# A change to a kernel

A Trainium2 kernel in raw Bass. Each change is traced through the code before it is run; then its result is given, and at the end why.

## The inputs

From the reference program:

~~~python
kernel_name = 'mk_gnn_ffn_d1_gnn_r32_cb6c92'
~~~

The reference program's inputs, by name, type and shape:

~~~text
x: float32 [3125, 256]
src: int32 [50000]
dst: int32 [50000]
edge_attr_64: float32 [50000, 64]
L0_gnn_W: float32 [256, 256]
L0_gnn_W_e: float32 [64, 256]
L0_gnn_att_src: float32 [8, 32]
L0_gnn_att_dst: float32 [8, 32]
L0_gnn_att_edge: float32 [8, 32]
L0_gnn_bias: float32 [256]
L0_gnn_gamma: float32 [256]
L0_gnn_beta: float32 [256]
L0_ffn_Wg: float32 [256, 8]
L0_ffn_bg: float32 [8]
L0_ffn_W1: float32 [8, 256, 1024]
L0_ffn_b1: float32 [8, 1024]
L0_ffn_W2: float32 [8, 1024, 256]
L0_ffn_b2: float32 [8, 256]
~~~

## The kernel

This version passes the check below. Parts that the changes do not touch are left out, as marked.

~~~python
import concourse.bass as bass
from concourse import mybir
from contextlib import ExitStack
F32 = mybir.dt.float32
BF16 = mybir.dt.bfloat16
I32 = mybir.dt.int32
U32 = mybir.dt.uint32
ALU = mybir.AluOpType
ACT = mybir.ActivationFunctionType
AX = mybir.AxisListType
ENG = mybir.EngineType
P = 128
BIG = 1.0e30
DMA = 16
class Step:
    def __init__(self, j, off):
        self.j, self.off, self.slot = j, off, off % 2
    def times(self, k, plus=0):
        return k * self.off + plus if self.j is None else self.j * (2 * k) + (k * self.off + plus)
    def uses(self, k):
        n = self.off // 2 + 1
        return k * n if self.j is None else self.j * k + k * n
    def next(self):
        return Step(self.j, self.off + 1)
class Counts:
# ... lines 26 to 30 left out
    def start(self, engine, which):
        for name in self.names[which]:
            engine.sem_inc(self.sems[name], 1)
    def wait(self, engine, name, value):
        engine.wait_ge(self.sems[name], value + 1)
def load_row(nc, engine, row, highest):
    return nc.values_load_multi_w_load_instructions(row, engines=[engine], min_val=0, max_val=highest)[1]
def two_step_loop(engine, steps, body):
    with engine.Fori(0, steps // 2) as j:
        body(Step(j, 0))
        body(Step(j, 1))
    if steps % 2:
        body(Step(None, steps - 1))
def build(nc, x, edges, edge_attr, W, W_e, att_src, att_dst, att_edge, g_bias, g_gamma, g_beta,
          Wg, bg, W1, b1, W2, b2, out):
    N, D = x.shape
    E, EDIM = edge_attr.shape
    HEADS, C = att_src.shape
    NX, _, HID = W1.shape
    KD = D // P
    KH = HID // P
    NT = -(-N // P)
    LAST = N - (NT - 1) * P
    CW = C + 1
    TW = HEADS * CW
# ... lines 56 to 62 stand in the diff
    SLOPE = 0.2
    assert GH == P and N > (NT - 1) * P and XS % 2 == 0
    table = nc.dram_tensor("node_table", (N, TW), F32).ap()
    slots_in = nc.dram_tensor("slots_in", ((XS + 2) * P, D), F32).ap()
    slots_out = nc.dram_tensor("slots_out", (XS * P, D), F32).ap()
    top = ExitStack()
# ... lines 69 to 74 left out
    with top:
        X = sb("X", [P, NT, D])
# ... lines 77 to 80 left out
        before = sb("before", [P, P])
# ... lines 82 to 84 left out
        iota_p = sb("iota_p", [P, 1])
# ... lines 86 to 88 left out
        eps = sb("eps", [P, 1])
# ... lines 90 to 98 left out
        with graph:
# ... lines 100 to 109 left out
            with prep:
# ... lines 111 to 128 left out
                first = ps("first", [P, GT])
# ... lines 130 to 157 left out
                with nc.Block() as block:
                    @block.sync
                    def _(sp):
                        sp.dma_start(dsti[:, :], edges[1, :].rearrange("(p f) -> p f", f=400)).then_inc(dst_in, DMA)
                        sp.wait_ge(consts, 1)
                        sp.dma_start(X[:, 0:NT - 1, :], x[0:(NT - 1) * P, :].rearrange("(t p) d -> p t d", p=P)
                                     ).then_inc(x_in, DMA)
                        sp.dma_start(X[0:LAST, NT - 1, :], x[(NT - 1) * P:N, :]).then_inc(x_in, DMA)
# ... lines 166 to 169 left out
                        for i in range(P // EDIM):
                            sp.dma_start(We[i * EDIM:(i + 1) * EDIM, :], W_e).then_inc(w_in, DMA)
# ... lines 172 to 174 left out
                        for t in range(NT):
                            rows = P if t < NT - 1 else LAST
                            sp.wait_ge(xp_copied, t + 1)
                            sp.dma_start(table[t * P:t * P + rows, :], TB[0:rows, t % 2, :]
                                         ).then_inc(table_out[t % 2], DMA)
                        for i in range(2):
                            sp.wait_ge(table_out[i], len(range(i, NT, 2)) * DMA)
                        sp.wait_ge(zero_set, 1)
# ... lines 183 to 188 left out
                        sp.wait_ge(zeros_out, -(-(XS + 2) // 8) * DMA)
# ... lines 190 to 213 left out
                    def _(dve):
# ... lines 215 to 224 left out
                        dve.sem_inc(counts_done, 1)
# ... lines 226 to 234 left out
                        for k in range(KD):
                            for i in range(2):
# ... lines 237 to 240 left out
                                link(nc.vector.tensor_reduce(dst, fold[:, i, k, :].rearrange("p (h c) -> p h c", c=C),
                                                             axis=AX.X, op=ALU.add))
                        link(nc.vector.tensor_tensor(fold[:, 2, 0, :], We[:, :], attb[:, 2, :], ALU.mult))
                        link(nc.vector.memset(We8[:, :, :], 0.0))
                        for i in range(P // EDIM):
                            half = slice(i * EDIM, (i + 1) * EDIM)
                            link(nc.vector.tensor_reduce(We8[half, i, :], fold[half, 2, 0, :].rearrange("p (h c) -> p h c", c=C),
                                                         axis=AX.X, op=ALU.add))
                        dve.sem_inc(folded, 1)
                        dve.wait_ge(std_done, 1)
                        link(nc.vector.reciprocal(rstd[:, :], rstd[:, :]))
                        for t in range(NT):
                            nc.vector.tensor_scalar(XN[:, t, :], X[:, t, :], mv[:, t, 0:1], rstd[:, t:t + 1],
                                                    ALU.subtract, ALU.mult).then_inc(xn_done, 1)
# ... lines 255 to 260 left out
                        dve.sem_inc(tiles_in, 1)
# ... lines 262 to 275 left out
                        dve.sem_inc(masks_done, 1)
# ... lines 277 to 300 left out
                    def _(act):
                        act.wait_ge(consts, 3)
                        act.wait_ge(var_done, 1)
                        nc.scalar.activation(rstd[:, :], mv[:, :, 1], ACT.Sqrt, bias=eps[:, :]).then_inc(std_done, 1)
                        for t in range(NT):
# ... lines 306 to 314 left out
                            nc.scalar.copy(TB[:, t % 2, :], pY[t % 2][:, 0:TW]).then_inc(xp_copied, 1)
# ... lines 316 to 345 left out
            with edge:
                es = lambda name, shape, dt=F32: sb(name, shape, dt, edge)
                two = range(2)
                SDi = [es(f"SDi{i}", [2 * G, P], I32) for i in two]
                SDf = es("SDf", [P, P])
                AT = es("AT", [P, G, EDIM])
                ATT = es("ATT", [P, G // 2, P])
                srcI = [es(f"srcI{i}", [P, G], I32) for i in two]
                dloc = es("dloc", [P, G])
                dst8 = es("dst8", [P, G, HEADS])
                OH = es("OH", [P, G, P])
                OHb = [es(f"OHb{i}", [P, G, P], BF16) for i in two]
                OHT = [es(f"OHT{i}", [P, G, P], BF16) for i in two]
                gath = [es(f"gath{i}", [P, G, TW]) for i in two]
# ... lines 360 to 367 left out
                endp = es("endp", [P, 4, G, HEADS], BF16)
# ... lines 369 to 371 left out
                penR = [es(f"penR{i}", [P, HEADS, G]) for i in two]
                mF = es("mF", [P, HEADS, G + 1])
                mR = es("mR", [P, HEADS, G])
                F = es("F", [P, HEADS, G + 1])
                R = es("R", [P, HEADS, G])
                M = es("M", [P, HEADS, G])
                Mp = es("Mp", [P, 3, HEADS, G], BF16)
                Mrest = es("Mrest", [P, HEADS, G])
# ... lines 380 to 385 stand in the diff
                pC = [pb(f"pC{i}", [P, 512], F32, edge) for i in two]
                es_ = lambda name: sem(name, edge)
                sd_landed = [es_(f"sd_landed{i}") for i in two]
                attr_landed = es_("attr_landed")
                g_landed = [es_(f"g_landed{i}") for i in two]
                S = Counts(es_,
                           sp="fetch_begun",
                           pool="gather_begun",
                           dve="init sd_taken src_ready dloc_ready dst_ready oh_ready dt_copied steps_done end_ready "
                               "pen_ready logit_sum alpha_ready scanned runend_ready end0_ready endr_ready end1_ready "
                               "ends_ready absent_ready mt_ready mr_ready f_done r_done max_ready mp0_ready mpr_ready "
                               "mp1_ready mp_ready diff_ready carry_ready sarg0_ready sarg_ready arg_ready weighted "
                               "acc_done rescaled",
                           act="turned_copied pens_ready oh_wide sc_ready ea_ready",
# ... lines 400 to 405 stand in the diff
                        def fetch(q, first):
                            rows = load_row(nc, ENG.SP, edge_row[0:1, bass.ds(q.times(G), G)], E - P)
                            if not first:
# ... lines 409 to 434 stand in the diff
                    def _(dve):
                        v = nc.vector
                        def when(name, value):
                            S.wait(dve, name, value)
                        S.start(dve, "dve")
                        v.memset(SDf[:, :], 0.0)
                        for i in two:
# ... lines 442 to 449 left out
                        def ids_to_float(q):
                            dve.wait_ge(sd_landed[q.slot], q.uses(G * DMA))
                            when("sd_turned", q.times(1))
                            v.tensor_copy(SDf[0:2 * G, :], SDi[q.slot][:, :]).then_inc(S["sd_taken"], 1)
                        def ids_by_edge(q):
                            when("sd_turned", q.times(1, 1))
                            ids = pA[q.slot][:, 0:2 * G].rearrange("p (t two) -> p t two", two=2)
                            v.tensor_copy(srcI[q.slot][:, :], ids[:, :, 0]).then_inc(S["src_ready"], 1)
                            v.tensor_tensor(dloc[:, :], ids[:, :, 1], geo[:, bass.ds(q.times(G), G)], ALU.subtract
# ... lines 459 to 591 stand in the diff
                            if not first:
# ... lines 593 to 629 stand in the diff
                        def when(name, value):
                            S.wait(pe, name, value)
                        def turn_ids(q):
                            when("sd_taken", q.times(1, 1))
                            nc.tensor.transpose(pA[q.slot][:, 0:P], SDf[:, :], ident[:, :]
                                                ).then_inc(S["sd_turned"], 1)
                        def fill(q, f, first):
                            if not (first and f < 2):
# ... lines 638 to 648 left out
                            last.then_inc(S["turned"], 1)
                        def turn_attr(q, first):
                            pe.wait_ge(attr_landed, q.times(G * DMA, G * DMA))
                            for f in range(2):
                                fill(q, f, first)
                        def turn_one_hot(q, first):
                            when("oh_ready", q.times(1, 1))
                            for f in range(2, FILLS):
                                fill(q, f, first)
                        def logits(q):
                            offs = load_row(nc, ENG.PE, ad_off[0:1, bass.ds(q.times(G), G)], (NT - 1) * HEADS)
                            when("dst_ready", q.times(1, 1))
                            when("turned_copied", q.times(FILLS, FILLS))
                            for t in range(0, G, 2):
                                nc.tensor.matmul(pA[q.slot][:, P + t * HEADS:P + (t + 2) * HEADS], ATT[:, t // 2, :],
                                                 We8[:, :, :].rearrange("p a h -> p (a h)"),
                                                 start=(t == 0), stop=False)
                            for t in range(G):
                                for i in range(3):
                                    last = nc.tensor.matmul(pA[q.slot][:, P + t * HEADS:P + (t + 1) * HEADS],
                                                            OHT[q.slot][:, t, :],
                                                            AD3[:, i, bass.ds(offs[t], HEADS)],
                                                            start=False, stop=(t == G - 1 and i == 2))
                            last.then_inc(S["logits_done"], 1)
# ... lines 673 to 691 stand in the diff
                                                 start=(t == 0), stop=False)
                                nc.tensor.matmul(m_out[:, 0, t, :], OHb[q.slot][:, t, :], endp[:, 1, t, :],
                                                 start=False, stop=False)
# ... lines 695 to 702 stand in the diff
                                                            OHT[q.slot][:, t, :], Mp[:, i, :, t],
# ... lines 704 to 724 stand in the diff
            ls = lambda name, shape, dt=F32: sb(name, shape, dt, late)
            b1_b = ls("b1_b", [P, NX * HID])
            b2_b = ls("b2_b", [P, NX * D])
            pos_i = ls("pos_i", [P, 2, NT], I32)
            w_top = ls("w_top", [P, 2, NT])
# ... lines 730 to 734 left out
            with route:
# ... lines 736 to 785 left out
                with nc.Block() as block:
                    @block.sync
                    def _(sp):
                        for b, a in ((bias_b, g_bias), (gamma_b, g_gamma), (beta_b, g_beta)):
                            sp.dma_start(b[:, :], a.partition_broadcast(P)).then_inc(affine_in, DMA)
                        sp.dma_start(Wg_s[:, :, :], Wg.rearrange("(k p) e -> p k e", p=P)).then_inc(gate_in, DMA)
                        sp.dma_start(bg_b[:, :], bg.partition_broadcast(P)).then_inc(gate_in, DMA)
# ... lines 793 to 797 left out
                    def _(pool):
# ... lines 799 to 806 left out
                        for t in range(NT):
                            for k in range(2):
                                nc.gpsimd.indirect_dma_start(
                                    out=slots_in[:, :],
                                    out_offset=bass.IndirectOffsetOnAxis(ap=pos_i[:, k, t:t + 1], axis=0),
# ... lines 812 to 815 left out
                    def _(dve):
# ... lines 817 to 823 left out
                        def norm_stats(done):
# ... lines 825 to 829 left out
                            last.then_inc(done, 1)
# ... lines 831 to 866 left out
                        for t in range(NT):
                            v.tensor_scalar(XN[:, t, :], Y[:, t, :], mv[:, t, 0:1], rstd[:, t:t + 1],
                                            ALU.subtract, ALU.mult).then_inc(z_done, 1)
# ... lines 870 to 902 left out
                        dve.sem_inc(sel_done, 1)
# ... lines 904 to 936 left out
                        dve.sem_inc(pos_done, 1)
# ... lines 938 to 961 left out
                    def _(act):
                        act.wait_ge(var1, 1)
                        nc.scalar.activation(rstd[:, :], mv[:, :, 1], ACT.Sqrt, bias=eps[:, :]).then_inc(std1, 1)
                        act.wait_ge(var2, 1)
                        nc.scalar.activation(rstd[:, :], mv[:, :, 1], ACT.Sqrt, bias=eps[:, :]).then_inc(std2, 1)
# ... lines 967 to 1000 left out
            with ffn:
                fs = lambda name, shape, dt=F32: sb(name, shape, dt, ffn)
                two = range(2)
# ... lines 1004 to 1020 left out
                with nc.Block() as block:
                    @block.sync
                    def _(sp):
                        def fetch(i, first):
                            row = sp.snap(i.times(P))
                            if not first:
                                T.wait(sp, "z_turned", i.times(1, -1))
                            sp.dma_start(Z[i.slot][:, :], slots_in[bass.ds(row, P), :]
                                         ).then_inc(z_landed[i.slot], DMA)
# ... lines 1030 to 1033 left out
                    def _(pool):
                        T.start(pool, "pool")
                        for e in range(2, NX):
                            done = pool.value_load(t_end[0:1, e - 2:e - 1], min_val=0, max_val=XS)
# ... lines 1038 to 1057 left out
                        def step(i):
                            if i.slot == 0:
                                nc.scalar.activation(warm[:, :], iota_p[:, :], ACT.Gelu)
                            T.wait(act, "h_turned", i.times(1, 1))
                            for k in two:
                                last = nc.scalar.copy(HT[i.slot][:, 4 * k:4 * k + 4, :],
                                                      pTh[k][:, :].rearrange("p (a b) -> p a b", b=P))
                            last.then_inc(T["h_copied"], 1)
                            gelu(i.next(), False)
                            store(i)
# ... lines 1068 to 1091 left out
                        def step(i):
                            off = dve.value_load(biases_flat[0:1, bass.ds(i.times(4, 1), 1)],
                                                 min_val=0, max_val=(NX - 1) * D)
                            bias(i.next(), False)
                            z_copy(i.next().next())
                            T.wait(dve, "down_done", i.times(1, 1))
                            dve.wait_ge(y_out[i.slot], i.uses(DMA))
                            v.tensor_tensor(Yo[i.slot][:, :], pY2[:, 0:D], b2_b[:, bass.ds(off, D)], ALU.add
                                            ).then_inc(T["y_ready"], 1)
# ... lines 1101 to 1212 left out
~~~

## The check

Each version is built for the chip and then run in the instruction-level simulator with its race detector on. The run must end, and the outputs must be finite and agree with the reference within bounds. A version can fail by a data race, a semaphore race, a deadlock, NaN or inf, wrong values, a read of memory that it has not written, or a refusal by the build. The simulator fills memory that was never written with NaN and refuses most reads of bytes that still belong to an earlier tile. The race detector takes semaphore waits and drains, with what follows from them, as order. Queue order serves between TensorE's matmuls and transposes, except in the row-tile case below; on another engine it does not order a compute instruction's write after an earlier compute instruction's read, whatever the distance. It also counts as data races, when nothing orders them, two engines on one PSUM bank and 32-partition quadrant, reads included; two matmuls from different row tiles of one tiling mode into one bank and quadrant; and two Pool instructions in which different Q7 cores both read or both write the same 16 partitions, the cores being counted from each operand's start partition. A wait on an engine's compute instruction covers its earlier compute instructions. Most reads of SBUF or PSUM bytes last written under another tensor's name are refused, padding included.

## Change 1, to the kernel above

~~~diff
--- before.py
+++ after.py
@@ -56,7 +56,7 @@
     G = 16
     GROUPS = -(-((E - 1) // P + 1 + NT) // G)
     TILES = GROUPS * G
-    GT = TILES + G
+    GT = TILES + 3 * G
     GH = G * HEADS
     XS = (2 * N + NX * (P - 1)) // P
     EPS = 1e-5
@@ -380,6 +380,7 @@
                 sarg = es("sarg", [P, HEADS])
                 sc = es("sc", [P, HEADS])
                 arg = es("arg", [P, G, HEADS])
+                warm_exp = es("warm_exp", [P, 1])
                 pA = [pb(f"pA{i}", [P, 512], F32, edge) for i in two]
                 pB = pb("pB", [P, 512], F32, edge)
                 pT = [pb(f"pT{i}", [P, 1024], BF16, edge) for i in two]
@@ -400,6 +401,7 @@
                            pe="sd_turned turned logits_done dt_turned alpha_turned ends_turned segmax_done "
                               "shift_done agg_done")
                 FILLS = 2 + 2
+                q0, q1, q2 = Step(None, 0), Step(None, 1), Step(None, 2)
                 with nc.Block() as block:
                     @block.sync
                     def _(sp):
@@ -409,26 +411,42 @@
                                 S.wait(sp, "turned", q.times(FILLS, 2 - FILLS))
                                 sp.sem_inc(S["fetch_begun"], 1)
                             for t in range(G):
-                                e0 = rows[t]
-                                sp.dma_start(SDi[q.slot][2 * t:2 * t + 2, :], edges[:, bass.ds(e0, P)]
+                                sp.dma_start(SDi[q.slot][2 * t:2 * t + 2, :], edges[:, bass.ds(rows[t], P)]
                                              ).then_inc(sd_landed[q.slot], DMA)
-                                sp.dma_start(AT[:, t, :], edge_attr[bass.ds(e0, P), :]
+                            for t in range(G):
+                                sp.dma_start(AT[:, t, :], edge_attr[bass.ds(rows[t], P), :]
                                              ).then_inc(attr_landed, DMA)
                         S.start(sp, "sp")
-                        fetch(Step(None, 0), True)
-                        two_step_loop(sp, GROUPS, lambda q: fetch(q.next(), False))
+                        fetch(q0, True)
+                        fetch(q1, False)
+                        fetch(q2, False)
+                        two_step_loop(sp, GROUPS, lambda q: fetch(q.next().next().next(), False))
+                        sp.wait_ge(attr_landed, (GROUPS + 3) * G * DMA)
+                        for i in two:
+                            sp.wait_ge(sd_landed[i], len(range(i, GROUPS + 3, 2)) * G * DMA)
                     @block.gpsimd
                     def _(pool):
-                        def gather(q):
+                        def gather(q, t):
+                            nc.gpsimd.indirect_dma_start(
+                                out=gath[q.slot][:, t, :], out_offset=None, in_=table[:, :],
+                                in_offset=bass.IndirectOffsetOnAxis(ap=srcI[q.slot][:, t:t + 1], axis=0),
+                            ).then_inc(g_landed[q.slot], DMA)
+                        def step(q):
+                            nx2 = q.next().next()
+                            S.wait(pool, "src_ready", nx2.times(1, 1))
+                            for t in range(0, G, 2):
+                                S.wait(pool, "agg_done", q.times(G, t + 2))
+                                pool.sem_inc(S["gather_begun"], 1)
+                                gather(nx2, t)
+                                gather(nx2, t + 1)
+                        S.start(pool, "pool")
+                        for q in (q0, q1):
                             S.wait(pool, "src_ready", q.times(1, 1))
-                            pool.sem_inc(S["gather_begun"], 1)
                             for t in range(G):
-                                nc.gpsimd.indirect_dma_start(
-                                    out=gath[q.slot][:, t, :], out_offset=None, in_=table[:, :],
-                                    in_offset=bass.IndirectOffsetOnAxis(ap=srcI[q.slot][:, t:t + 1], axis=0),
-                                ).then_inc(g_landed[q.slot], DMA)
-                        S.start(pool, "pool")
-                        two_step_loop(pool, GROUPS, gather)
+                                gather(q, t)
+                        two_step_loop(pool, GROUPS, step)
+                        for i in two:
+                            pool.wait_ge(g_landed[i], len(range(i, GROUPS + 2, 2)) * G * DMA)
                     def flat(a):
                         return a.rearrange("p a b -> p (a b)")
                     @block.vector
@@ -459,133 +477,211 @@
                                             ).then_inc(S["dloc_ready"], 1)
                             v.tensor_copy(dst8[:, :, :], ids[:, :, 1].unsqueeze(2).broadcast_to([P, G, HEADS])
                                           ).then_inc(S["dst_ready"], 1)
-                        def one_hot(q):
+                        def one_hot(q, first=False):
                             when("dloc_ready", q.times(1, 1))
+                            if not first:
+                                when("oh_wide", q.times(4, -4))
                             v.tensor_tensor(OHb[q.slot][:, :, :],
                                             iota_row[:, :].unsqueeze(1).broadcast_to([P, G, P]),
                                             dloc[:, :].unsqueeze(2).broadcast_to([P, G, P]), ALU.is_equal
                                             ).then_inc(S["oh_ready"], 1)
-                        def segments(q):
+                        def segments_turned(q):
                             when("dt_turned", q.times(1, 1))
                             v.tensor_copy(dT[:, :], pA[q.slot][:, P + GH:P + GH + P]
                                           ).then_inc(S["dt_copied"], 1)
+                        def segments_step(q):
                             when("dt_copied", q.times(1, 1))
                             v.tensor_tensor(step_[:, 1:P], dT[:, 1:P], dT[:, 0:P - 1], ALU.subtract
                                             ).then_inc(S["steps_done"], 1)
+                        def segments_marks(q):
                             when("steps_done", q.times(1, 1))
                             v.tensor_scalar(seg_end[q.slot][:, 0:P - 1], step_[:, 1:P], 0.0, None, ALU.not_equal
                                             ).then_inc(S["end_ready"], 1)
                             v.tensor_scalar(seg_pen[q.slot][:, 1:P], step_[:, 1:P], 0.0, -BIG, ALU.not_equal,
                                             ALU.mult).then_inc(S["pen_ready"], 1)
-                        def step(q):
-                            nx = q.next()
-                            done = q.times(1, 1)
+                        def logits_sum(q):
                             dve.wait_ge(g_landed[q.slot], q.uses(G * DMA))
-                            when("logits_done", done)
-                            g4 = gath[q.slot][:, :, :].rearrange("p t (h c) -> p t h c", c=CW)
+                            when("logits_done", q.times(1, 1))
                             v.tensor_tensor(al0[:, :, :], pA[q.slot][:, P:P + GH].rearrange(
-                                "p (t h) -> p t h", h=HEADS), g4[:, :, :, C], ALU.add).then_inc(S["logit_sum"], 1)
-                            ids_to_float(nx)
-                            when("logit_sum", done)
+                                "p (t h) -> p t h", h=HEADS), gath4[q.slot][:, :, :, C], ALU.add
+                                            ).then_inc(S["logit_sum"], 1)
+                        def leaky(q):
+                            when("logit_sum", q.times(1, 1))
                             v.scalar_tensor_tensor(al[:, :, :], al0[:, :, :], SLOPE, al0[:, :, :], ALU.mult, ALU.max
                                                    ).then_inc(S["alpha_ready"], 1)
-                            ids_by_edge(nx)
-                            when("alpha_turned", done)
-                            when("pen_ready", done)
+                        def scan_runs(q):
+                            when("alpha_turned", q.times(1, 1))
+                            when("pen_ready", q.times(1, 1))
                             v.tensor_tensor_scan(run[:, :], seg_pen[q.slot][:, :], pB[:, 0:P], -BIG, ALU.add, ALU.max
                                                  ).then_inc(S["scanned"], 1)
-                            when("scanned", done)
+                        def keep_ends(q):
+                            when("scanned", q.times(1, 1))
                             v.tensor_tensor(runend[:, :], run[:, :], seg_end[q.slot][:, :], ALU.mult
                                             ).then_inc(S["runend_ready"], 1)
-                            one_hot(nx)
-                            when("ends_turned", done)
-                            part = [endp[:, i, :, :].rearrange("p t h -> p (t h)") for i in range(4)]
+                        part = [endp[:, i, :, :].rearrange("p t h -> p (t h)") for i in range(4)]
+                        def end_part0(q):
+                            when("ends_turned", q.times(1, 1))
                             v.tensor_copy(part[0], pB[:, P:2 * P]).then_inc(S["end0_ready"], 1)
                             v.tensor_copy(part[3], pB[:, 2 * P:3 * P])
-                            when("end0_ready", done)
+                        def end_rest(q):
+                            when("end0_ready", q.times(1, 1))
                             v.tensor_tensor(rest[:, :], pB[:, P:2 * P], part[0], ALU.subtract
                                             ).then_inc(S["endr_ready"], 1)
-                            when("endr_ready", done)
+                        def end_part1(q):
+                            when("endr_ready", q.times(1, 1))
                             v.tensor_copy(part[1], rest[:, :]).then_inc(S["end1_ready"], 1)
-                            when("end1_ready", done)
+                        def end_part2(q):
+                            when("end1_ready", q.times(1, 1))
                             v.tensor_tensor(part[2], rest[:, :], part[1], ALU.subtract
                                             ).then_inc(S["ends_ready"], 1)
-                            when("segmax_done", done)
+                        def tile_absent(q):
+                            when("segmax_done", q.times(1, 1))
                             v.tensor_scalar(absent[:, :, :], pB[:, GH:2 * GH].rearrange("p (t h) -> p t h", h=HEADS),
                                             BIG, -BIG, ALU.mult, ALU.add).then_inc(S["absent_ready"], 1)
-                            when("absent_ready", done)
+                        def tile_max(q):
+                            when("absent_ready", q.times(1, 1))
                             when("carry_ready", q.times(1))
                             v.tensor_tensor(mF[:, :, 1:G + 1], pB[:, 0:GH].rearrange("p (t h) -> p h t", h=HEADS),
                                             absent[:, :, :].rearrange("p t h -> p h t"), ALU.add
                                             ).then_inc(S["mt_ready"], 1)
-                            when("mt_ready", done)
-                            when("pens_ready", done)
+                        def scan_forward(q):
+                            when("mt_ready", q.times(1, 1))
+                            when("pens_ready", q.times(1, 1))
                             v.tensor_copy(mR[:, :, :], mF[:, :, 1:G + 1]).then_inc(S["mr_ready"], 1)
                             v.tensor_tensor_scan(flat(F[:, :, :]), flat(penF[q.slot][:, :, :]), flat(mF[:, :, :]),
                                                  -BIG, ALU.add, ALU.max).then_inc(S["f_done"], 1)
-                            when("mr_ready", done)
+                        def scan_back(q):
+                            when("mr_ready", q.times(1, 1))
                             v.tensor_tensor_scan(flat(R[:, :, :])[:, ::-1], flat(penR[q.slot][:, :, :])[:, ::-1],
                                                  flat(mR[:, :, :])[:, ::-1], -BIG, ALU.add, ALU.max
                                                  ).then_inc(S["r_done"], 1)
-                            when("r_done", done)
-                            when("f_done", done)
+                        def bin_max(q):
+                            when("r_done", q.times(1, 1))
+                            when("f_done", q.times(1, 1))
                             v.tensor_tensor(M[:, :, :], F[:, :, 1:G + 1], R[:, :, :], ALU.max
                                             ).then_inc(S["max_ready"], 1)
-                            when("max_ready", done)
+                        def max_part0(q):
+                            when("max_ready", q.times(1, 1))
                             v.tensor_copy(Mp[:, 0, :, :], M[:, :, :]).then_inc(S["mp0_ready"], 1)
                             v.tensor_tensor(sarg[:, :], mF[:, :, 0], M[:, :, 0], ALU.subtract
                                             ).then_inc(S["sarg0_ready"], 1)
-                            when("mp0_ready", done)
+                        def max_rest(q):
+                            when("mp0_ready", q.times(1, 1))
                             v.tensor_tensor(Mrest[:, :, :], M[:, :, :], Mp[:, 0, :, :], ALU.subtract
                                             ).then_inc(S["mpr_ready"], 1)
-                            when("sarg0_ready", done)
+                            when("sarg0_ready", q.times(1, 1))
                             v.tensor_copy(mF[:, :, 0], M[:, :, G - 1]).then_inc(S["carry_ready"], 1)
-                            when("mpr_ready", done)
+                        def max_part1(q):
+                            when("mpr_ready", q.times(1, 1))
                             v.tensor_copy(Mp[:, 1, :, :], Mrest[:, :, :]).then_inc(S["mp1_ready"], 1)
-                            when("mp1_ready", done)
+                        def max_part2(q):
+                            when("mp1_ready", q.times(1, 1))
                             v.tensor_tensor(Mp[:, 2, :, :], Mrest[:, :, :], Mp[:, 1, :, :], ALU.subtract
                                             ).then_inc(S["mp_ready"], 1)
                             when("sc_ready", q.times(1))
                             v.tensor_scalar(sarg[:, :], sarg[:, :], penb[:, bass.ds(q.times(G), 1)], None, ALU.add
                                             ).then_inc(S["sarg_ready"], 1)
-                            when("shift_done", done)
+                        def exponents(q):
+                            when("shift_done", q.times(1, 1))
                             v.tensor_tensor(arg[:, :, :], al[:, :, :],
                                             pB[:, 3 * P:3 * P + GH].rearrange("p (t h) -> p t h", h=HEADS),
                                             ALU.subtract).then_inc(S["diff_ready"], 1)
-                            when("diff_ready", done)
+                        def keep_low(q):
+                            when("diff_ready", q.times(1, 1))
                             v.tensor_scalar_min(arg[:, :, :], arg[:, :, :], 0.0).then_inc(S["arg_ready"], 1)
+                        def step(q):
+                            nx = q.next()
+                            nx2 = nx.next()
+                            nx3 = nx2.next()
+                            g4 = gath4[q.slot]
                             offs = load_row(nc, ENG.DVE, acc_off[0:1, bass.ds(q.times(G), G)], (NT - 1) * TW)
-                            when("sc_ready", done)
-                            when("acc_done", q.times(G))
                             head = acc[:, bass.ds(offs[0], TW)].rearrange("p (h c) -> p h c", c=CW)
-                            v.tensor_tensor(head, head, sc[:, :].unsqueeze(2).broadcast_to([P, HEADS, CW]), ALU.mult
-                                            ).then_inc(S["rescaled"], 1)
-                            when("ea_ready", done)
                             def weigh(t):
-                                v.tensor_tensor(g4[:, t, :, 0:C], g4[:, t, :, 0:C],
-                                                g4[:, t, :, C].unsqueeze(2).broadcast_to([P, HEADS, C]), ALU.mult
-                                                ).then_inc(S["weighted"], 1)
-                            weigh(0)
-                            weigh(1)
-                            for t in range(G):
-                                if t + 2 < G:
-                                    weigh(t + 2)
+                                v.tensor_tensor(g4[:, t:t + 2, :, 0:C], g4[:, t:t + 2, :, 0:C],
+                                                g4[:, t:t + 2, :, C].unsqueeze(3).broadcast_to([P, 2, HEADS, C]),
+                                                ALU.mult).then_inc(S["weighted"], 1)
+                            def add(t):
                                 when("agg_done", q.times(G, t + 1))
                                 when("acc_done", q.times(G, t))
                                 if t == 0:
-                                    when("rescaled", done)
+                                    when("rescaled", q.times(1, 1))
                                 a = acc[:, bass.ds(offs[t], TW)]
                                 v.tensor_tensor(a, a, pC[t % 2][:, 0:TW], ALU.add).then_inc(S["acc_done"], 1)
-                            segments(nx)
-                        q0 = Step(None, 0)
+                            when("ea_ready", q.times(1, 1))
+                            weigh(0)
+                            when("sc_ready", q.times(1, 1))
+                            when("acc_done", q.times(G))
+                            v.tensor_tensor(head, head, sc[:, :].unsqueeze(2).broadcast_to([P, HEADS, CW]), ALU.mult
+                                            ).then_inc(S["rescaled"], 1)
+                            weigh(2)
+                            add(0)
+                            add(1)
+                            weigh(4)
+                            add(2)
+                            logits_sum(nx)
+                            add(3)
+                            leaky(nx)
+                            weigh(6)
+                            scan_runs(nx)
+                            add(4)
+                            keep_ends(nx)
+                            one_hot(nx2)
+                            end_part0(nx)
+                            add(5)
+                            end_rest(nx)
+                            weigh(8)
+                            end_part1(nx)
+                            add(6)
+                            end_part2(nx)
+                            add(7)
+                            weigh(10)
+                            tile_absent(nx)
+                            add(8)
+                            tile_max(nx)
+                            ids_to_float(nx3)
+                            scan_forward(nx)
+                            add(9)
+                            scan_back(nx)
+                            weigh(12)
+                            bin_max(nx)
+                            add(10)
+                            max_part0(nx)
+                            segments_turned(nx2)
+                            max_rest(nx)
+                            segments_step(nx2)
+                            max_part1(nx)
+                            weigh(14)
+                            max_part2(nx)
+                            segments_marks(nx2)
+                            add(11)
+                            add(12)
+                            exponents(nx)
+                            add(13)
+                            keep_low(nx)
+                            ids_by_edge(nx3)
+                            add(14)
+                            add(15)
+                        gath4 = [g[:, :, :].rearrange("p t (h c) -> p t h c", c=CW) for g in gath]
                         ids_to_float(q0)
                         ids_by_edge(q0)
-                        one_hot(q0)
-                        segments(q0)
+                        one_hot(q0, first=True)
+                        for stage in (segments_turned, segments_step, segments_marks):
+                            stage(q0)
+                        ids_to_float(q1)
+                        ids_by_edge(q1)
+                        for stage in (logits_sum, leaky, scan_runs, keep_ends, end_part0, end_rest, end_part1,
+                                      end_part2, tile_absent, tile_max, scan_forward, scan_back, bin_max,
+                                      max_part0, max_rest, max_part1, max_part2, exponents, keep_low):
+                            stage(q0)
+                        one_hot(q1, first=True)
+                        for stage in (segments_turned, segments_step, segments_marks):
+                            stage(q1)
+                        ids_to_float(q2)
+                        ids_by_edge(q2)
                         two_step_loop(dve, GROUPS, step)
                     @block.scalar
                     def _(act):
-                        def prepare(q, first):
+                        def penalties(q, first):
                             S.wait(act, "init", 1)
                             p16 = penb[:, bass.ds(q.times(G), G)].unsqueeze(1).broadcast_to([P, HEADS, G])
                             p15 = penb[:, bass.ds(q.times(G, 1), G - 1)].unsqueeze(1).broadcast_to([P, HEADS, G - 1])
@@ -593,37 +689,61 @@
                                 S.wait(act, "max_ready", q.times(1, -1))
                             nc.scalar.copy(penF[q.slot][:, :, 1:G + 1], p16)
                             nc.scalar.copy(penR[q.slot][:, :, 0:G - 1], p15).then_inc(S["pens_ready"], 1)
+                        def attributes(q):
+                            S.wait(act, "logits_done", q.times(1))
+                            for f in range(2):
+                                S.wait(act, "turned", q.times(FILLS, f + 1))
+                                nc.scalar.copy(ATT[:, 4 * f:4 * f + 4, :],
+                                               pT[f % 2][:, :].bitcast(F32).rearrange("p (a b) -> p a b", b=P)
+                                               ).then_inc(S["turned_copied"], 1)
+                        def one_hots_turned(q, first):
                             if not first:
                                 S.wait(act, "shift_done", q.times(1, -1))
-                                S.wait(act, "logits_done", q.times(1))
-                            for f in range(FILLS):
+                            for f in range(2, FILLS):
                                 S.wait(act, "turned", q.times(FILLS, f + 1))
-                                if f < 2:
-                                    nc.scalar.copy(ATT[:, 4 * f:4 * f + 4, :],
-                                                   pT[f % 2][:, :].bitcast(F32).rearrange("p (a b) -> p a b", b=P)
-                                                   ).then_inc(S["turned_copied"], 1)
-                                else:
-                                    nc.scalar.copy(OHT[q.slot][:, 8 * (f - 2):8 * (f - 2) + 8, :],
-                                                   pT[f % 2][:, :].rearrange("p (a b) -> p a b", b=P)
-                                                   ).then_inc(S["turned_copied"], 1)
-                        def widen(q):
+                                nc.scalar.copy(OHT[q.slot][:, 8 * (f - 2):8 * (f - 2) + 8, :],
+                                               pT[f % 2][:, :].rearrange("p (a b) -> p a b", b=P)
+                                               ).then_inc(S["turned_copied"], 1)
+                        def widen(q, k):
                             S.wait(act, "oh_ready", q.times(1, 1))
-                            S.wait(act, "agg_done", q.times(G))
-                            for k in range(4):
-                                nc.scalar.copy(OH[:, 4 * k:4 * k + 4, :], OHb[q.slot][:, 4 * k:4 * k + 4, :]
-                                               ).then_inc(S["oh_wide"], 1)
-                        def step(q):
-                            widen(q)
-                            prepare(q.next(), False)
-                            done = q.times(1, 1)
-                            S.wait(act, "sarg_ready", done)
+                            S.wait(act, "agg_done", q.times(G, 4 * k + 4 - G))
+                            nc.scalar.copy(OH[:, 4 * k:4 * k + 4, :], OHb[q.slot][:, 4 * k:4 * k + 4, :]
+                                           ).then_inc(S["oh_wide"], 1)
+                        def shrink(q):
+                            S.wait(act, "sarg_ready", q.times(1, 1))
                             S.wait(act, "rescaled", q.times(1))
                             nc.scalar.activation(sc[:, :], sarg[:, :], ACT.Exp).then_inc(S["sc_ready"], 1)
-                            S.wait(act, "arg_ready", done)
+                        def weights(q):
+                            S.wait(act, "arg_ready", q.times(1, 1))
                             g4 = gath[q.slot][:, :, :].rearrange("p t (h c) -> p t h c", c=CW)
                             nc.scalar.activation(g4[:, :, :, C], arg[:, :, :], ACT.Exp).then_inc(S["ea_ready"], 1)
+                        def step(q):
+                            nx = q.next()
+                            nx2 = nx.next()
+                            if q.slot == 0:
+                                nc.scalar.activation(warm_exp[:, :], eps[:, :], ACT.Exp)
+                            attributes(nx2)
+                            widen(nx, 0)
+                            one_hots_turned(nx2, False)
+                            widen(nx, 1)
+                            penalties(nx2, False)
+                            shrink(nx)
+                            widen(nx, 2)
+                            weights(nx)
+                            widen(nx, 3)
                         S.start(act, "act")
-                        prepare(Step(None, 0), True)
+                        penalties(q0, True)
+                        attributes(q0)
+                        one_hots_turned(q0, True)
+                        shrink(q0)
+                        weights(q0)
+                        penalties(q1, True)
+                        attributes(q1)
+                        one_hots_turned(q1, True)
+                        S.wait(act, "oh_ready", 1)
+                        for k in range(4):
+                            nc.scalar.copy(OH[:, 4 * k:4 * k + 4, :], OHb[0][:, 4 * k:4 * k + 4, :]
+                                           ).then_inc(S["oh_wide"], 1)
                         two_step_loop(act, GROUPS, step)
                     @block.tensor
                     def _(pe):
@@ -673,19 +793,17 @@
                             nc.tensor.transpose(pA[q.slot][:, P + GH:P + GH + P],
                                                 dst8[:, :, :].rearrange("p t h -> p (t h)"), ident[:, :]
                                                 ).then_inc(S["dt_turned"], 1)
-                        def step(q):
-                            nx = q.next()
-                            done = q.times(1, 1)
-                            turn_ids(nx)
-                            when("alpha_ready", done)
+                        def turn_alpha(q):
+                            when("alpha_ready", q.times(1, 1))
                             nc.tensor.transpose(pB[:, 0:P], al[:, :, :].rearrange("p t h -> p (t h)"), ident[:, :]
                                                 ).then_inc(S["alpha_turned"], 1)
-                            turn_attr(nx, False)
-                            when("runend_ready", done)
+                        def turn_ends(q):
+                            when("runend_ready", q.times(1, 1))
                             nc.tensor.transpose(pB[:, P:2 * P], runend[:, :], ident[:, :])
                             nc.tensor.transpose(pB[:, 2 * P:3 * P], seg_end[q.slot][:, :], ident[:, :]
                                                 ).then_inc(S["ends_turned"], 1)
-                            when("ends_ready", done)
+                        def node_max(q):
+                            when("ends_ready", q.times(1, 1))
                             m_out = pB[:, 0:2 * GH].rearrange("p (a t h) -> p a t h", a=2, h=HEADS)
                             for t in range(G):
                                 nc.tensor.matmul(m_out[:, :, t, :], OHb[q.slot][:, t, :], endp[:, 0:4:3, t, :],
@@ -695,8 +813,8 @@
                                 last = nc.tensor.matmul(m_out[:, 0, t, :], OHb[q.slot][:, t, :], endp[:, 2, t, :],
                                                         start=False, stop=(t == G - 1))
                             last.then_inc(S["segmax_done"], 1)
-                            turn_one_hot(nx, False)
-                            when("mp_ready", done)
+                        def edge_max(q):
+                            when("mp_ready", q.times(1, 1))
                             for t in range(G):
                                 for i in range(3):
                                     last = nc.tensor.matmul(pB[:, 3 * P + t * HEADS:3 * P + (t + 1) * HEADS],
@@ -704,21 +822,46 @@
                                                             start=(t == 0 and i == 0),
                                                             stop=(t == G - 1 and i == 2))
                             last.then_inc(S["shift_done"], 1)
-                            logits(nx)
-                            for t in range(G):
-                                when("weighted", q.times(G, t + 1))
-                                if t % 4 == 0:
+                        def step(q):
+                            nx = q.next()
+                            nx2 = nx.next()
+                            def sums(*tiles):
+                                for t in tiles:
+                                    when("weighted", q.times(G // 2, t // 2 + 1))
                                     when("oh_wide", q.times(4, t // 4 + 1))
-                                if t >= 2:
-                                    when("acc_done", q.times(G, t - 1))
-                                nc.tensor.matmul(pC[t % 2][:, 0:TW], OH[:, t, :], gath[q.slot][:, t, :],
-                                                 start=True, stop=True).then_inc(S["agg_done"], 1)
+                                    if t >= 2:
+                                        when("acc_done", q.times(G, t - 1))
+                                    nc.tensor.matmul(pC[t % 2][:, 0:TW], OH[:, t, :], gath[q.slot][:, t, :],
+                                                     start=True, stop=True).then_inc(S["agg_done"], 1)
+                            sums(0, 1)
+                            turn_attr(nx2, False)
+                            sums(2, 3)
+                            turn_alpha(nx)
+                            sums(4)
+                            turn_ends(nx)
+                            sums(5)
+                            turn_one_hot(nx2, False)
+                            sums(6)
+                            node_max(nx)
+                            sums(7, 8)
+                            logits(nx2)
+                            sums(9, 10)
+                            turn_ids(nx2.next())
+                            sums(11)
+                            edge_max(nx)
+                            sums(12, 13, 14, 15)
                         S.start(pe, "pe")
-                        q0 = Step(None, 0)
                         turn_ids(q0)
                         turn_attr(q0, True)
                         turn_one_hot(q0, True)
                         logits(q0)
+                        turn_ids(q1)
+                        for stage in (turn_alpha, turn_ends, node_max, edge_max):
+                            stage(q0)
+                        turn_attr(q1, False)
+                        turn_one_hot(q1, False)
+                        logits(q1)
+                        turn_ids(q2)
                         two_step_loop(pe, GROUPS, step)
         late = ExitStack()
         with late:
~~~

### Trace

**Step 1, the hunks.**
- `warm_exp`: a new [P,1] SBUF tensor, written by ScalarE. `q0, q1, q2` are shared steps.
- SP: three fetches up front, then `q.next().next().next()`. DMAs are split into two loops, with tail waits on `attr_landed` and `sd_landed`.
- Pool: gathers for `q0` and `q1` up front, then `nx2` in pairs behind `agg_done`, with tail waits on `g_landed`.
- DVE: the step is cut into stages for `nx`, `nx2` and `nx3`. `weigh` covers two tiles, and `one_hot` waits `oh_wide`.
- ACT: `prepare` is split, and `widen` works per quarter of `OH`.
- PE: `sums` is interleaved with stages on `pA`, `pB`, `pT` and `pC`.

**Step 2, lengths.** The largest index is `nx3 = GROUPS+2`, whose slice ends at (GROUPS+3)·16 = `GT`. SP fetches 3 + GROUPS groups, matching `(GROUPS + 3) * G * DMA`. Gathers cover 0..GROUPS+1, matching `range(i, GROUPS + 2, 2)`. The growth is 32 columns. The preparation code for the extra columns is left out.

**Step 3, fetch reuse.** Can fetch n overwrite live data? It waits `turned` ≥ 4n−2, the end of `turn_attr(n-1)`, so `AT` is free. `SDi[n%2]` was read by `ids_to_float(n-2)`. PE ran `turn_ids(n-2)`, which waits on `sd_taken`, before that point. For n=2, `turned` ≥ 6 follows `turn_ids(q1)`, hence `sd_taken` ≥ 2. Each landing semaphore therefore has its old wait met before new increments begin.

**Step 4, gathers.** In step q, tile pair t waits `agg_done` ≥ 16q+t+2, so both matmuls reading those rows are complete. At q=0, t=0 the value is 2; at t=14 it is 16. Those matmuls had waited on `weighted`, which follows ACT's `ea_ready`. Thus the DVE and ACT accesses also precede the DMA. `srcI[nx3.slot]` is rewritten after `logits_sum(nx)` waited for every gather of nx, which used that list. The prologue's `ids_by_edge(q2)` follows `logits_sum(q0)` likewise.

**Step 5, single-buffered ids.** Is `dloc` overwritten after `one_hot` without order, given that DVE queue order does not serve? `ids_by_edge(nx3)` waits `sd_turned`. PE issues `turn_ids(nx3)` after `turn_one_hot(nx2)`, which waited `oh_ready`. The same increment follows `logits(nx2)`, which read `dst8`. The prologue has `turn_ids(q1)` after `logits(q0)`, and `turn_ids(q2)` after `logits(q1)`.

**Step 6, pA banks.** `turn_ids(nx3)` writes the bank holding nx's logits. It waits `sd_taken`, incremented by `ids_to_float(nx3)` after `logits_sum(nx)` on DVE, so that read is covered. `logits(nx2)` waits `dst_ready`, the last of the three id reads. `segments_turned(nx2)` waits `dt_turned`. No accumulation group is open when a transpose starts in its bank.

**Step 7, pB and pC.** `turn_alpha(nx)` waits `alpha_ready`, which comes after `exponents(q)` in the previous DVE step. `turn_ends` waits `runend_ready`, `node_max` waits `ends_ready`, and `edge_max` waits `mp_ready`. Each follows every earlier DVE read of `pB`. For `pC`, tiles 0 and 1 have no `acc_done` wait. Could they meet `add(14)` or `add(15)`? Both need `weighted` ≥ 8q+1, from `weigh(0)`, queued after those adds, so a wait on it covers them. Tile 9 waits `acc_done` ≥ 16q+8, which is `add(7)`.

**Step 8, one-hots.** `one_hot(nx2)` reuses `OHb[q.slot]` and waits `oh_wide` ≥ 4(q+1), which is all widening through group q. `node_max(q)` was covered by `segmax_done` in the previous step. `widen(nx, k)` waits `agg_done` ≥ 16q+4k+4, so quarter k of `OH` has been consumed. PE asks for 4q+t//4+1. The prologue's four copies give 4, enough for `one_hot(q2)` in step 0. `OHT` waits `shift_done` ≥ q+1 and `ATT` waits `logits_done` ≥ q+2; both name the previous readers.

**Step 9, DVE scratch.** `al` is rewritten after `keep_low` waited `diff_ready`. `step_` is rewritten after `scan_runs(nx)` waited `pen_ready`. `M` and `mF` wait on `carry_ready`. `Mp` is free after `shift_done`, and `endp` after `segmax_done`. `arg` is free after `ea_ready` ≥ q+1, and `sarg` after `sc_ready`. `penF[q.slot]` is rewritten after `max_ready` ≥ q+1. `sc` is rewritten after `rescaled` ≥ q+1.

**Step 10, operands.** `weigh` uses [P,2,HEADS,C], three free dims. The Trainium skill's scalar-operand page calls the tensor-tensor layout three 3-D patterns, and the SBUF page says the partition count is carried separately. Besides, `TW = HEADS * CW` makes the first two free dims mergeable. There are eight calls per step, and `sums` counts `G // 2`. `warm_exp` reads `eps`, which the passing code already uses as bias. Its repeated writes are separated by the `sc_ready` → `rescaled` round trip.

**Step 11, prologue deadlock.** DVE reaches `sd_taken`=1, PE turns, `oh_ready`=1, ACT copies four fills, and `logits(q0)` runs. `ids_to_float(q1)` gives `sd_taken`=2 and PE runs `turn_ids(q1)`. DVE then climbs q0's stages against PE's four; `scan_forward` needs `pens_ready` ≥ 1, set first by ACT. ACT's `shrink(q0)` needs `rescaled` ≥ 0. `turn_attr(q1)` needs 512 on `attr_landed`, issued after `turned` ≥ 2. `logits(q1)` and `turn_ids(q2)` follow, the latter on `sd_taken`=3.

**Step 12, a middle step.** `turn_alpha` sits after tile 3; DVE needs agg 16q+4 before `leaky`, already given. `turn_ends` needs `keep_ends`, behind `add(4)`, and tile 4 is before it. `turn_one_hot` needs `oh_ready`, whose `oh_wide` belongs to the previous ACT step. `node_max` needs `end_part2`, behind `add(6)`, and tile 6 is before it. `add(9)` waits for tile 9, after `logits(nx2)`, whose copies ACT makes before its later widens. `edge_max` needs `max_part2`, behind `add(10)`. `add(12)` lies after `mp_ready`, so PE passes `edge_max` to tile 12. `fetch(nx3)` needs only this step's `turn_attr(nx2)`. No cycle appears, and the last step has the same shape.

**Step 13, surplus groups.** Group GROUPS now passes through max and exponent stages. `arg` is clamped at 0, the penalties are finite at 1e30, and the results reach no `acc` update. Their prepared rows rest on unseen lines.

**Step 14, forecast.** No fault was found. The riskiest new access is the gather into `gath[q.slot]` during the same group's sums, closed by `S.wait(pool, "agg_done", q.times(G, t + 2))`. Residual risk lies in the unseen preparation for `GT` and in space. A pass is expected.

Verdict before the run: it passes the check (chance of passing: 84 in 100).

### Result

The version passed the check.

## Why change 1 passed

A near version produced NaN or inf:

~~~text
NonfiniteError: dt.float32@iota_p_set:[[1, 128], [1, 1]]_acted has 39 nonfinite elements, 30.46875%
~~~

From that version to this one:

~~~diff
--- before.py
+++ after.py
@@ -422,4 +422,7 @@
                         fetch(q2, False)
                         two_step_loop(sp, GROUPS, lambda q: fetch(q.next().next().next(), False))
+                        sp.wait_ge(attr_landed, (GROUPS + 3) * G * DMA)
+                        for i in two:
+                            sp.wait_ge(sd_landed[i], len(range(i, GROUPS + 3, 2)) * G * DMA)
                     @block.gpsimd
                     def _(pool):
@@ -443,4 +446,6 @@
                                 gather(q, t)
                         two_step_loop(pool, GROUPS, step)
+                        for i in two:
+                            pool.wait_ge(g_landed[i], len(range(i, GROUPS + 2, 2)) * G * DMA)
                     def flat(a):
                         return a.rearrange("p a b -> p (a b)")
@@ -717,5 +722,5 @@
                             nx2 = nx.next()
                             if q.slot == 0:
-                                nc.scalar.activation(warm_exp[:, :], iota_p[:, :], ACT.Exp)
+                                nc.scalar.activation(warm_exp[:, :], eps[:, :], ACT.Exp)
                             attributes(nx2)
                             widen(nx, 0)
~~~

The easy break is a throwaway instruction. `warm_exp` seems never read for a result, but the simulator still checks what ScalarE writes. The passing line is `nc.scalar.activation(warm_exp[:, :], eps[:, :], ACT.Exp)`. `EPS = 1e-5` is printed, so exp gives about 1 in each of the 128 partitions; the write of `eps` itself is in left-out lines, though its use as `bias=eps[:, :]` fits.

The near version read `iota_p`. Its message names a tensor derived from `iota_p_set` with 39 nonfinite elements, 30.46875% of 128. If `iota_p` holds the partition numbers 0 to 127, exp overflows fp32 from 89 upward, and 89 to 127 is 39 values. The count fits exactly. The rule comes from the message: a nonfinite result of a ScalarE activation stops the run, even in a tile that feeds nothing.

`ACT.Gelu` over `iota_p` stands in the untouched FFN block harmlessly, because Gelu of 127 is about 127. The function protects it there, not the operand.

The near version also lacked the tail waits on `attr_landed`, `sd_landed` and `g_landed`. The message says nothing about them, and their removal alone was not run.

The pipeline's reuse is held by waits such as `S.wait(pool, "agg_done", q.times(G, t + 2))`, before a gather overwrites the two rows just summed.

On a chip. No chip run of this version is shown, and a pass in the simulator leaves that open.

The trace in hindsight. The forecast was right. Steps 3 to 9, 11 and 12 carried it by closing buffer reuse and progress with printed waits. Recounted against the code: 4n−2, 512, 8q+1, 16q+8 and 4(q+1) all hold. Step 10 was incomplete: it closed `warm_exp` on `eps` being "already uses as bias" and on write order, without asking whether exp of the operand is finite. Steps 2 and 13 rested on left-out preparation for `GT`; for the simulator the pass settles that doubt, the surplus group's finiteness and the space.

To carry over. When an instruction is added only to warm an activation table, evaluate the function over every partition's value of its input, since an unused output is still checked for NaN and inf. An operand safe under Gelu need not be safe under Exp.
